# A change to a kernel

A Trainium2 kernel in raw Bass. Each change is traced through the code before it is run; then its result is given, and at the end why.

## The inputs

From the reference program:

~~~python
kernel_name = 'mk_xattn_seq_d1_seqx_r4_64a91f'
~~~

The reference program's inputs, by name, type and shape:

~~~text
x: float32 [16, 112, 320]
ctx_2048: float32 [16, 375, 512]
fside_S_0: float32 [112]
L0_xattn_W_q: float32 [320, 320]
L0_xattn_W_k: float32 [512, 320]
L0_xattn_W_v: float32 [512, 320]
L0_xattn_W_k_ip: float32 [512, 320]
L0_xattn_W_v_ip: float32 [512, 320]
L0_xattn_W_out: float32 [320, 320]
L0_xattn_b_out: float32 [320]
~~~

## The kernel

This version passes the check below. Parts that the changes do not touch are left out, as marked.

~~~python
import concourse.bass as bass
from concourse import mybir
from concourse.alu_op_type import AluOpType as ALU
from contextlib import ExitStack
F32 = mybir.dt.float32
F16 = mybir.dt.float16
ACT = mybir.ActivationFunctionType
AX = mybir.AxisListType
B, S, C = 16, 112, 320
T, E = 375, 512
NIP = 4
TX = T - NIP
H = 20
DH = C // H
P = 128
EC = E // P
CC = (C + P - 1) // P
# ... lines 18 to 20 left out
TROWS = [min(TC, TX - i * TC) for i in range(NT)]
VW = DH + 1 + NIP
NB = 18
# ... lines 24 to 29 left out
META = 1 + NIP
EPS = 1e-12
SEM_SCALE = 0.5
W_UP = 64.0
G_DOWN = 1.0 / 64.0
Q_SCALE = DH ** -0.5
# ... lines 36 to 43 stand in the diff
NL = 4
WHOLE = (PIECE_Q, PIECES_K[-1], PIECE_TURN_G)
MAKE_STEP, TAKE_STEP = {}, {}
# ... lines 47 to 50 left out
NX = EC + 1
PIECES_TEXT, PIECE_X = tuple(range(EC)), EC
SPLIT_STEP = {2: 0, 4: 1, 7: 2, 9: 3, 11: 4}
POOL_LATER = 2
POOL_PIECES = (2, 3, PIECE_X)
DVE_PIECES = tuple(k for k in range(NX) if k not in POOL_PIECES)
# ... lines 57 to 75 left out
T_PAD = NT * P
K_PITCH = T_PAD
OWN_ROW, EXTRA_ROW, ROW_STEP = (0, 1, 4, 5), (2, 3, 6, 7), 8
def part(a, k):
# ... lines 80 to 87 left out
def place(a, k):
    return START_ORDER.index(k) if a.n == 0 else k
def channels(j):
    return P if j < CC - 1 else CR
class Batch:
    def __init__(self, n, odd, pair):
        self.n, self.odd, self.pair = n, odd, pair
    def next(self):
        return Batch(self.n + 1, 1 - self.odd, self.pair + self.odd)
    def last(self):
        return Batch(self.n - 1, 1 - self.odd, self.pair - (1 - self.odd))
def build(nc, x, x_t, ctx_t, ip, ip_t, mask, w_q, w_k, w_v, w_k_ip, w_v_ip, w_out, b_out, out):
# ... lines 100 to 105 left out
    with stack:
        def sb(name, shape, dt=F32):
            return stack.enter_context(nc.sbuf_tensor(name, shape, dt))
        def ps(name, shape):
            return stack.enter_context(nc.psum_tensor(name, shape, F32))
        def sem(name):
            return stack.enter_context(nc.semaphore(name))
        ident = sb("ident", [P, P])
# ... lines 114 to 117 left out
        wq_sb = sb("wq_sb", [P, CC, CC * P])
        wo_sb = sb("wo_sb", [P, CC, C])
        wq_hi = sb("wq_hi", [P, CC, CC * P], F16)
        wq_lo = sb("wq_lo", [P, CC, CC * P], F16)
        wo_hi = sb("wo_hi", [P, CC, C], F16)
        wo_lo = sb("wo_lo", [P, CC, C], F16)
        w_raw = sb("w_raw", [P, EC, 4, C])
        w_hi = sb("w_hi", [P, EC, 2, C], F16)
        w_lo = sb("w_lo", [P, EC, 2, C], F16)
        wk_last = sb("wk_last", [P, EC, 2, CR], F16)
        ip_rows = sb("ip_rows", [B * NIP, E])
        ip_sq = sb("ip_sq", [B * NIP, E])
        ip_norm = sb("ip_norm", [B * NIP, 4])
        minus_half = sb("minus_half", [P, H])
        ip_diag = sb("ip_diag", [B * NIP, B * NIP])
        ip_inv = sb("ip_inv", [S, NIP, B])
# ... lines 134 to 139 stand in the diff
        x_sb = [sb(f"x_sb{i}", [S, C]) for i in range(2)]
        xt_sb = [sb(f"xt_sb{i}", [P, CC, S]) for i in range(2)]
        x_bias = [sb(f"x_bias{i}", [S, C]) for i in range(2)]
        text_hi = [sb(f"text_hi{i}", [P, EC, T_PAD], F16) for i in range(2)]
        text_lo = [sb(f"text_lo{i}", [P, EC, T_PAD], F16) for i in range(2)]
        x_hi = sb("x_hi", [P, CC, S], F16)
        x_lo = sb("x_lo", [P, CC, S], F16)
        k_hi = sb("k_hi", [P, CC, K_PITCH], F16)
# ... lines 148 to 152 left out
        q_st = [sb(f"q_st{i}", [P, NB, P], F16) for i in range(2)]
# ... lines 154 to 171 left out
        fexp = sb("fexp", [S, H, NIP])
        fprob = sb("fprob", [S, H, NIP])
        fprob_T = sb("fprob_T", [H * NIP, S])
        text_out = sb("text_out", [S, C])
# ... lines 176 to 178 left out
        out_sb = sb("out_sb", [S, C])
        ps_score = [ps(f"ps_score{i}", [P, 512]) for i in range(2)]
        ps_pT = ps("ps_pT", [P, 512])
        ps_gram = [ps(f"ps_gram{i}", [P, 512]) for i in range(2)]
# ... lines 183 to 188 stand in the diff
        s_xt = [sem(f"s_xt{i}") for i in range(2)]
        s_ctx0 = [sem(f"s_ctx0_{e}") for e in range(EC)]
        s_vip_out, s_vip_in = sem("s_vip_out"), sem("s_vip_in")
        s_kst = [sem(f"s_kst{i}") for i in range(2)]
        s_qst = [sem(f"s_qst{i}") for i in range(2)]
        s_first = sem("s_first")
        s_k_out, s_q_out = ([sem(f"s_{n}_out{i}") for i in range(2)] for n in "kq")
        s_move_out, s_moved, s_store = sem("s_move_out"), sem("s_moved"), sem("s_store")
        s_zero, s_const, s_stack, s_wsplit_hi, s_wsplit_lo = (sem(n) for n in ("s_zero", "s_const", "s_stack", "s_wsplit_hi", "s_wsplit_lo"))
        s_wk_last = sem("s_wk_last")
        s_pool_set, s_fill, s_ipsq, s_ipdiag = sem("s_pool_set"), sem("s_fill"), sem("s_ipsq"), sem("s_ipdiag")
        s_setup_pe, s_setup_ev = sem("s_setup_pe"), sem("s_setup_ev")
        s_prep, s_prep_hi, s_prep_lo, s_part_lo = sem("s_prep"), sem("s_prep_hi"), sem("s_prep_lo"), sem("s_part_lo")
        s_split_hi, s_split_lo, s_split_pool = sem("s_split_hi"), sem("s_split_lo"), sem("s_split_pool")
        s_xbias, s_kip = sem("s_xbias"), sem("s_kip")
        s_score, s_low, s_prob = sem("s_score"), sem("s_low"), sem("s_prob")
        s_ip_score = sem("s_ip_score")
        s_pT, s_pT_hi, s_pT_lo = sem("s_pT"), sem("s_pT_hi"), sem("s_pT_lo")
        s_prob_16, s_dual = sem("s_prob_16"), sem("s_dual")
        s_gram, s_val, s_quad, s_half = sem("s_gram"), sem("s_val"), sem("s_quad"), sem("s_half")
        s_early = sem("s_early")
        s_vals, s_chain, s_soft, s_rn = sem("s_vals"), sem("s_chain"), sem("s_soft"), sem("s_rn")
        s_fin_exp, s_attn_hi = sem("s_fin_exp"), sem("s_attn_hi")
        s_text_out, s_fin, s_fin_ev = sem("s_text_out"), sem("s_fin"), sem("s_fin_ev")
        SETUP_BANKS = (ps_prep[0], ps_gram[0], ps_gram[1])
        block = stack.enter_context(nc.Block())
        def reached(eng, s, value):
            if not (isinstance(value, int) and value <= 0):
                eng.wait_ge(s, value)
# ... lines 218 to 221 left out
        def load_rows(eng, dst, src, s):
            eng.dma_start(dst[:, 0:CC - 1, 0:C], src[0:(CC - 1) * P, :].rearrange("(c p) n -> p c n", p=P)).then_inc(s, 16)
            eng.dma_start(dst[0:CR, CC - 1, 0:C], src[(CC - 1) * P:C, :]).then_inc(s, 16)
        def load_context_weight(eng, i):
            eng.dma_start(w_raw[:, :, i, :], (w_k, w_v, w_k_ip, w_v_ip)[i].rearrange("(c p) n -> p c n", p=P)).then_inc(s_w[i], 16)
        def q_to_dram(eng, a, hl):
            eng.dma_start(q_bounce[a.odd, hl].rearrange("(c p) s -> p c s", p=P), (q_hi, q_lo)[hl][:, :, :]).then_inc(s_q_out[hl], 16)
        def k_to_dram(eng, a, hl, c0=0, c1=CC):
            eng.dma_start(k_bounce[a.odd, hl, c0 * P:c1 * P].rearrange("(c p) t -> p c t", p=P), (k_hi, k_lo)[hl][:, c0:c1, :]).then_inc(s_k_out[hl], 16)
        def stack_q(eng, a, term, s):
            src, p0 = q_bounce[a.odd, term // 2], OWN_ROW[term]
            eng.dma_start(q_st[a.odd][p0:P:ROW_STEP, :, 0:S], src[0:NB * DH].rearrange("(t p) s -> p t s", p=DH)).then_inc(s, 16)
        def stack_q_extra(eng, a, term, e, s):
            p0, c0 = EXTRA_ROW[term], (NB + e) * DH - (CC - 1) * P
            eng.dma_start(q_st[a.odd][p0:P:ROW_STEP, e * XP:(e + 1) * XP, S:P],
                          (q_hi, q_lo)[term // 2][c0:c0 + DH, CC - 1, :].rearrange("p (j c) -> p j c", c=XR)).then_inc(s, 16)
        def stack_k(eng, a, term, s, t0=0, t1=NB):
            src, p0 = k_bounce[a.odd, term % 2], OWN_ROW[term]
            eng.dma_start(k_st[a.odd][p0:P:ROW_STEP, t0:t1, :], src[t0 * DH:t1 * DH].rearrange("(t p) s -> p t s", p=DH)).then_inc(s, 16)
        def stack_k_extra(eng, a, term, e, s):
            p0, c0 = EXTRA_ROW[term], (NB + e) * DH - (CC - 1) * P
            eng.dma_start(k_st[a.odd][p0:P:ROW_STEP, e * XP:(e + 1) * XP, :],
                          (k_hi, k_lo)[term % 2][c0:c0 + DH, CC - 1, :].unsqueeze(1).to_broadcast([DH, XP, K_PITCH])).then_inc(s, 16)
# ... lines 245 to 252 left out
        def _(sp):
            def load_ctx(a):
                sp.wait_ge(s_split_hi, NX * (a.n - 1) + PIECES_TEXT[-1] + 1)
                sp.wait_ge(s_split_lo, len(DVE_PIECES) * a.n)
                sp.wait_ge(s_split_pool, len(POOL_PIECES) * a.n - 1)
                sp.dma_start(ctx_sb[:, :, :], ctx_t[a.n, :, :].rearrange("(c p) t -> p c t", p=P)).then_inc(s_ctx, 16)
            def load_xt(a):
                reached(sp, s_split_hi, NX * (a.n - 1))
                reached(sp, s_split_pool, len(POOL_PIECES) * (a.n - 1))
                sp.dma_start(xt_sb[a.odd][:, 0:CC - 1, :], x_t[a.n, 0:(CC - 1) * P, :].rearrange("(c p) s -> p c s", p=P)).then_inc(s_xt[a.odd], 16)
                sp.dma_start(xt_sb[a.odd][0:CR, CC - 1, :], x_t[a.n, (CC - 1) * P:C, :]).then_inc(s_xt[a.odd], 16)
# ... lines 264 to 266 left out
            def bounce_q(a):
                if a.n >= 2:
                    sp.wait_ge(s_qst[a.odd], stacked_q(a.last().last()))
                sp.wait_ge(s_prep_hi, NM * a.n + place(a, PIECE_Q) + 1)
                q_to_dram(sp, a, 0)
                sp.wait_ge(s_prep_lo, NM * a.n + place(a, PIECE_Q) + 1)
                q_to_dram(sp, a, 1)
            def bring_q_extra(a, e, s):
                reached(sp, s_score, NB * (a.n - 1))
                sp.wait_ge(s_stack, 1)
                sp.wait_ge(s_prep_lo, NM * a.n + place(a, PIECE_Q) + 1)
                for term in range(4):
                    stack_q_extra(sp, a, term, e, s)
            def bring_q(a):
                for hl in range(2):
                    sp.wait_ge(s_q_out[hl], 16 * (a.n + 1))
                    for term in (2 * hl, 2 * hl + 1):
                        stack_q(sp, a, term, s_qst[a.odd])
            def bring_k_extra(a, e, s):
# ... lines 286 to 288 left out
                sp.wait_ge(s_prep_hi, NM * a.n + place(a, PIECES_K[-1]) + 1)
                sp.wait_ge(s_prep_lo, NM * a.n + place(a, PIECES_K[-1]) + 1)
                for term in (0, 2, 1, 3):
                    stack_k_extra(sp, a, term, e, s)
            def bounce_k(a, last, c0=0, c1=CC):
                if a.n >= 2:
                    sp.wait_ge(s_kst[a.odd], stacked_k(a.last().last()))
                sp.wait_ge(s_prep_hi, NM * a.n + place(a, last) + 1)
                k_to_dram(sp, a, 0, c0, c1)
                sp.wait_ge(s_prep_lo, NM * a.n + place(a, last) + 1)
                k_to_dram(sp, a, 1, c0, c1)
            def bring_k(a, s, t0=0, t1=NB, stores=2):
                for hl in range(2):
                    sp.wait_ge(s_k_out[hl], 16 * (a.n + stores))
                    for term in (hl, 2 + hl):
                        stack_k(sp, a, term, s, t0, t1)
# ... lines 305 to 310 left out
                sp.dma_start(meta_bounce.rearrange("e j p w -> p (e j) w"), meta[b.odd][S:P, 0:NBX, :]).then_inc(s_move_out, 16)
            def move_rows(b):
                sp.wait_ge(s_move_out, 32 * (b.n + 1))
# ... lines 314 to 320 stand in the diff
                sp.wait_ge(s_pool_set, 2)
                vip_view = scratch.rearrange("(n b) c -> n b c", n=NIP)
                for h in range(h0, h1):
                    sp.dma_start(vip_diag[h * NIP:(h + 1) * NIP, :, h * DH:(h + 1) * DH],
# ... lines 325 to 337 stand in the diff
            load_xt(Batch(1, 1, 0))
            load_ctx(Batch(1, 1, 0))
            sp.wait_ge(s_kip, 1)
# ... lines 341 to 349 stand in the diff
            load_rows(sp, wo_sb, w_out, s_wo)
            load_x(start)
# ... lines 352 to 382 left out
        def _(pool):
            for x_ in xt_sb:
                nc.gpsimd.memset(x_[:, CC - 1, :], 0.0)
            nc.gpsimd.memset(wq_sb[:, 0:CC - 1, C:CC * P], 0.0)
            for w_ in (wq_sb, wo_sb):
                last = nc.gpsimd.memset(w_[:, CC - 1, :], 0.0)
            last.then_inc(s_zero, 1)
            nc.gpsimd.memset(ident[:, :], 0.0).then_inc(s_fill, 1)
            pool.wait_ge(s_fill, 1)
            nc.gpsimd.affine_select(out=ident[:, :], in_=ident[:, :], compare_op=ALU.not_equal, fill=1.0,
# ... lines 393 to 398 stand in the diff
            for t_ in (pT_hi, pT_lo):
                nc.gpsimd.memset(t_[:, :, :, S:S_PAD], 0.0)
            for t_ in (kip_hi, kip_lo):
                nc.gpsimd.memset(t_[:, CC - 1, :, :], 0.0)
            nc.gpsimd.memset(ident_16[:, :], 0.0).then_inc(s_fill, 1)
# ... lines 404 to 410 stand in the diff
            nc.gpsimd.memset(attn[:, C:CC * P], 0.0)
            nc.gpsimd.memset(prob[:, :, TX:T], 0.0)
# ... lines 413 to 427 stand in the diff
            def residual(a):
                pool.wait_ge(s_x[a.odd], 16 * (a.pair + 1))
# ... lines 430 to 433 left out
            def batch_k_ip(a):
                pool.wait_ge(s_kst[1 - a.odd], stacked_k(a.last()))
                if a.n == 1:
                    pool.wait_ge(s_first, 2 * FIRST)
                for k_, ip in ((k_hi, kip_hi), (k_lo, kip_lo)):
                    last = nc.gpsimd.tensor_copy(k_[:, :, TX:T], ip[:, :, :, bass.ds(a.n, 1)].rearrange("p c n a -> p c (n a)"))
                last.then_inc(s_kip, 1)
            pool.wait_ge(s_ipsq, 1)
            pool.wait_ge(s_pool_set, 1)
            nc.gpsimd.tensor_tensor(ip_norm[:, 2:3], ip_norm[:, 1:2], minus_half[0:B * NIP, 0:1], ALU.pow).then_inc(s_pool_set, 1)
# ... lines 444 to 453 stand in the diff
                pool.wait_ge(s_prob_16, g + 1)
                reached(pool, s_quad, g - 1)
                nc.gpsimd.tensor_tensor(dual[0:r, t % 2, :], prob[0:r, g % 4, 0:TX], prob_16[0:r, t % 2, :], ALU.subtract).then_inc(s_dual, 1)
# ... lines 457 to 483 left out
            def body(b, prepare, turning, finishing):
                for t in range(NB):
# ... lines 486 to 498 left out
                    if turning and SPLIT_STEP.get(t - POOL_LATER) in POOL_PIECES:
                        split_lo(b.next().next(), SPLIT_STEP[t - POOL_LATER])
            def tail(b):
                for step in range(TEXT_OUT_STEP + 1):
                    end(b.last(), step)
# ... lines 504 to 518 stand in the diff
                part = range(half0 * EC // 2, half1 * EC // 2)
                if half0 == 0:
                    reached(pe, s_prep_lo, NM * a.n + place(a, k) + 1 - len(banks))
                    reached(pe, s_fin_ev, NF * (a.n - 2) + sum(step <= at for step in FINISH_STEP))
                if (k == PIECE_Q or k in PIECES_K and a.n) and half0 == 0:
# ... lines 524 to 530 stand in the diff
                    j = PIECES_K.index(k)
# ... lines 532 to 538 stand in the diff
                        for e in part:
                            nc.tensor.matmul(bank[:, 0:TX], wk_last[:, e, :, :].rearrange("p a c -> p (a c)"), text[0][:, e, 0:TX],
                                             start=(e == 0), stop=(e == EC - 1), skip_group_check=True)
                            last = nc.tensor.matmul(bank[:, 0:TX], wk_last[:, e, :, :].rearrange("p a c -> p (a c)"), text[1][:, e, 0:TX],
                                                    start=False, stop=(e == EC - 1), skip_group_check=True)
                elif k == PIECE_Q:
                    for j in range(CC):
                        last = split3(bank[:, j * S:(j + 1) * S], lambda h_, c: (wq_hi, wq_lo)[h_][:, c, j * P:(j + 1) * P],
                                      lambda h_, c: (x_hi, x_lo)[h_][:, c, :], CC)
                elif k in PIECES_G:
                    i = PIECES_G.index(k)
                    m, n0 = TROWS[i], i * TC
                    hi, lo = text
                    if k == PIECE_TURN_G and half0 == 0:
                        g, blocks = gram_hi[a.odd], bank[:, TURNED_G:G_DIAG].bitcast(F16)
# ... lines 554 to 563 stand in the diff
                            last = nc.tensor.matmul(bank[:, c:T - n0], l[:, e, n0:n0 + P], r_[:, e, n0 + c:T],
                                                    start=(e == 0 and term == 0), stop=(e == EC - 1 and term == 2), skip_group_check=True)
                else:
                    i = PIECES_V.index(k)
                    m, n0 = TROWS[i], i * TC
                    last = split3(bank[:, 0:C], lambda h_, e: text[h_][:, e, n0:n0 + P],
                                  lambda h_, e: w[h_][:, e, 1, :], EC, part)
                if half1 == 2:
                    last.then_inc(s_prep, 1)
            def scores(b, t):
                g = NB * b.n + t
                if t == 0:
                    if b.n == 0:
                        pe.wait_ge(s_first, 2 * FIRST)
                if t == (0 if b.n else XP):
                    pe.wait_ge(s_kst[b.odd], stacked_k(b))
                    pe.wait_ge(s_qst[b.odd], stacked_q(b))
# ... lines 581 to 591 left out
            def products(b, t):
# ... lines 593 to 600 left out
                def gram_part(i):
                    hi = pT_hi[0:TROWS[i], t % 2, i, :]
# ... lines 603 to 625 left out
            def finish(f, k, made):
                bank = ps_prep[(k + 1) % 2]
                pe.wait_ge(s_prep_lo, made)
                reached(pe, s_fin_ev, NF * f.n + k)
                if k == 0:
                    pe.wait_ge(s_soft, SOFT * (f.n + 1))
                    last = nc.tensor.transpose(bank[0:H * NIP, 0:S], fprob[:, :, :].rearrange("s h n -> s (h n)"), ident[0:S, 0:S])
                elif k == 1:
                    pe.wait_ge(s_vip_in, 16 * H)
                    last = nc.tensor.matmul(bank[0:S, 0:C], fprob_T[:, :], vip_diag[:, f.n, :] if isinstance(f.n, int)
                                            else vip_diag[:, bass.ds(f.n, 1), :].rearrange("p a c -> p (a c)"), start=True, stop=True)
                elif k == 2:
# ... lines 638 to 677 stand in the diff
                last = nc.tensor.matmul(ps_prep[1][0:64, 64:64 + C], ip_T[:, e, :], w_raw[:, e, 3, :], start=(e == 0), stop=(e == EC - 1))
            last.then_inc(s_setup_pe, 1)
            transposes(start, 0)
# ... lines 681 to 703 left out
        def _(act):
            def split_hi(a, k, first=False):
# ... lines 706 to 717 left out
                last.then_inc(s_split_hi, 1)
            def make_hi(a, k, banks=ps_prep):
                bank = banks[place(a, k) % len(banks)]
                act.wait_ge(s_prep, NM * a.n + place(a, k) + 1)
                if k in PIECES_K:
                    j = PIECES_K.index(k)
                    if k == PIECES_K[-1]:
                        reached(act, s_kst[1 - a.odd], stacked_k(a.last()))
                        reached(act, s_first, 2 * FIRST if a.n == 1 else 0)
                    m = channels(j)
                    last = nc.scalar.activation(k_hi[0:m, j, 0:TX], bank[0:m, 0:TX], ACT.Copy, scale=1.0 / W_UP)
                elif k == PIECE_Q:
                    reached(act, s_qst[1 - a.odd], stacked_q(a.last()))
                    reached(act, s_first, 2 * FIRST if a.n == 1 else 0)
                    last = nc.scalar.activation(q_hi[:, :, :], bank[:, 0:CC * S].rearrange("p (c s) -> p c s", s=S),
                                                ACT.Copy, scale=-Q_SCALE / W_UP)
                elif k in PIECES_G:
                    i = PIECES_G.index(k)
                    m, n0 = TROWS[i], i * TC
                    if i == 0:
                        reached(act, s_val, NB * (a.n - 1))
                    if k == PIECE_TURN_G:
                        nc.scalar.activation(gram_hi[a.odd][:, 1, 0:TC], bank[0:TC, TURNED_G:G_DIAG].bitcast(F16)[:, 0:TC], ACT.Copy)
                    nc.scalar.activation(gram_hi[a.odd][0:m, i, n0:TX], bank[0:m, 0:TX - n0], ACT.Copy, scale=G_DOWN)
                    if i < NT - 1:
                        nc.scalar.activation(gram_2hi[0:m, i, n0 + m:TX], bank[0:m, m:TX - n0], ACT.Copy, scale=2 * G_DOWN)
                    last = nc.scalar.activation(val[a.odd][0:m, i, :, DH + 1:VW],
                                                bank[0:m, TX - n0:T - n0].unsqueeze(1).to_broadcast([m, H, NIP]), ACT.Copy, scale=G_DOWN)
                else:
                    i = PIECES_V.index(k)
                    m = TROWS[i]
                    last = nc.scalar.activation(val[a.odd][0:m, i, :, 0:DH], bank[0:m, 0:C].rearrange("p (h d) -> p h d", d=DH),
                                                ACT.Copy, scale=1.0 / W_UP)
                last.then_inc(s_prep_hi, 1)
            def exps(b, t):
# ... lines 753 to 755 left out
                nc.scalar.activation(prob[0:r, g % 4, 0:TX], ps_score[t % 2][0:r, 0:TX], ACT.Exp, bias=low[0:r, g % 4:g % 4 + 1],
                                     scale=-1.0).then_inc(s_prob, 1)
                if t == 0:
                    reached(act, s_soft, SOFT * (b.n - 2) + SOFT_ARGS)
                nc.scalar.activation(meta[b.odd][0:r, t, 1:META], ps_score[t % 2][0:r, TX:T], ACT.Copy).then_inc(s_ip_score, 1)
            def probs_hi(b, t):
# ... lines 762 to 764 left out
                nc.scalar.activation(pT_hi[:, t % 2, :, 0:r], ps_pT[0:TC, 0:NT * r].rearrange("p (c s) -> p c s", s=r), ACT.Copy).then_inc(s_pT_hi, 1)
            def halve(b, t):
# ... lines 767 to 769 left out
                nc.scalar.activation(prob_16[0:r, t % 2, :], prob[0:r, g % 4, 0:TX], ACT.Copy, scale=0.5).then_inc(s_prob_16, 1)
            def half_out(b, n):
# ... lines 772 to 776 left out
                nc.scalar.activation(raw[0:r, t0:t1, 0:w], ps_val[0:r, 0:(t1 - t0) * BW].rearrange("p (t w) -> p t w", w=BW)[:, :, 0:w],
                                     ACT.Copy).then_inc(s_half, 1)
# ... lines 779 to 782 left out
            def attn_out(f):
                act.wait_ge(s_fin, NF * f.n + 3)
                nc.scalar.activation(attn_hi[:, :, :].rearrange("p c s -> p (c s)"), ps_prep[1][:, 0:CC * S], ACT.Copy).then_inc(s_attn_hi, 1)
            def store(f):
                act.wait_ge(s_fin_ev, NF * (f.n + 1))
                act.dma_start(out[f.n, :, :], out_sb[:, :]).then_inc(s_store, 16)
            start = Batch(0, 0, 0)
            def split_weight(hi, raw, s, loads):
# ... lines 791 to 819 stand in the diff
            make_hi(start, PIECES_V[1], SETUP_BANKS)
            exps(start, 0)
            exps(start, 1)
            make_hi(start, PIECES_V[2], SETUP_BANKS)
# ... lines 824 to 854 left out
            def tail(b):
# ... lines 856 to 858 left out
                act.wait_ge(s_store, 16 * B)
            all_batches(body, tail)
        @block.vector
        def _(dve):
            def low_part(out_, psum, scale, hi):
                return nc.vector.scalar_tensor_tensor(out=out_, in0=psum, scalar=scale, in1=hi, op0=ALU.mult, op1=ALU.subtract)
            def add_part(io, psum, scale):
                return nc.vector.scalar_tensor_tensor(out=io, in0=psum, scalar=scale, in1=io, op0=ALU.mult, op1=ALU.add)
            def split_lo(a, k):
                dve.wait_ge(s_split_hi, NX * a.n + k + 1)
                if k in PIECES_TEXT:
                    hi, lo = (t[a.odd][:, k, 0:T] for t in (text_hi, text_lo))
                    last = nc.vector.tensor_tensor(lo, ctx_sb[:, k, :], hi, ALU.subtract)
                else:
                    last = nc.vector.tensor_tensor(x_lo[:, :, :], xt_sb[a.odd][:, :, :], x_hi[:, :, :], ALU.subtract)
                last.then_inc(s_split_pool if k in POOL_PIECES else s_split_lo, 1)
            def make_lo(a, k, banks=ps_prep):
                bank = banks[place(a, k) % len(banks)]
                dve.wait_ge(s_prep_hi, NM * a.n + place(a, k) + 1)
                if k in PIECES_K:
                    j = PIECES_K.index(k)
                    m = channels(j)
                    if k == PIECES_K[-1]:
                        reached(dve, s_kst[1 - a.odd], stacked_k(a.last()))
                        reached(dve, s_first, 2 * FIRST if a.n == 1 else 0)
                    last = low_part(k_lo[0:m, j, 0:TX], bank[0:m, 0:TX], 1.0 / W_UP, k_hi[0:m, j, 0:TX])
                    if k == PIECES_K[-1]:
                        last.then_inc(s_part_lo, 1)
                        dve.wait_ge(s_part_lo, part(a, k))
                        last = add_part(k_lo[0:m, j, 0:TX], bank[m:2 * m, 0:TX], 1.0 / W_UP)
                elif k == PIECE_Q:
                    reached(dve, s_qst[1 - a.odd], stacked_q(a.last()))
                    reached(dve, s_first, 2 * FIRST if a.n == 1 else 0)
                    last = low_part(q_lo[:, :, :], bank[:, 0:CC * S].rearrange("p (c s) -> p c s", s=S), -Q_SCALE / W_UP, q_hi[:, :, :])
                elif k in PIECES_G:
                    i = PIECES_G.index(k)
                    m, n0 = TROWS[i], i * TC
                    if i == 0:
                        reached(dve, s_val, NB * (a.n - 1))
                    g, gl, v = gram_hi[a.odd], gram_lo[a.odd], val[a.odd]
                    low_part(gl[0:m, i, n0:n0 + m], bank[0:m, 0:m], G_DOWN, g[0:m, i, n0:n0 + m]).then_inc(s_part_lo, 1)
                    if i < NT - 1:
                        low_part(gl[0:m, i, n0 + m:TX], bank[0:m, m:TX - n0], 2 * G_DOWN, gram_2hi[0:m, i, n0 + m:TX])
                    low_part(v[0:m, i, :, VW + DH + 1:2 * VW],
                             bank[0:m, TX - n0:T - n0].unsqueeze(1).to_broadcast([m, H, NIP]), G_DOWN, v[0:m, i, :, DH + 1:VW])
                    if k == PIECE_TURN_G:
                        nc.vector.tensor_copy(g[0:m, 2, 0:2 * TC].rearrange("p (i t) -> p i t", t=TC),
                                              bank[0:m, TURNED_G:G_DIAG].bitcast(F16)[:, P:3 * P].rearrange("p (i t) -> p i t", t=P)[:, :, 0:TC])
                    dve.wait_ge(s_part_lo, part(a, k))
                    last = add_part(gl[0:m, i, n0:n0 + m], bank[0:m, G_DIAG:G_DIAG + m], 2 * G_DOWN)
                else:
                    i = PIECES_V.index(k)
                    m = TROWS[i]
                    last = low_part(val[a.odd][0:m, i, :, VW:VW + DH], bank[0:m, 0:C].rearrange("p (h d) -> p h d", d=DH),
                                    1.0 / W_UP, val[a.odd][0:m, i, :, 0:DH])
                last.then_inc(s_prep_lo, 1)
            def minimum(b, t):
# ... lines 916 to 918 left out
                nc.vector.tensor_reduce(low[0:r, g % 4:g % 4 + 1], ps_score[t % 2][0:r, 0:TX], AX.X, ALU.min).then_inc(s_low, 1)
            def probs_lo(b, t):
                g, r = NB * b.n + t, rows(t)
                dve.wait_ge(s_pT_hi, g + 1)
                nc.vector.tensor_tensor(pT_lo[:, t % 2, :, 0:r], ps_pT[0:TC, 0:NT * r].rearrange("p (c s) -> p c s", s=r),
                                        pT_hi[:, t % 2, :, 0:r], ALU.subtract).then_inc(s_pT_lo, 1)
# ... lines 925 to 990 left out
            def finish(f, k):
                bank = ps_prep[(k + 1) % 2]
                dve.wait_ge(s_fin, NF * f.n + k + 1)
                if k == 0:
                    last = nc.vector.tensor_copy(fprob_T[:, :], bank[0:H * NIP, 0:S])
                elif k == 1:
                    dve.wait_ge(s_text_out, f.n + 1)
                    last = nc.vector.tensor_tensor(attn[:, 0:C], bank[0:S, 0:C], text_out[:, :], ALU.add)
                elif k == 2:
                    dve.wait_ge(s_attn_hi, f.n + 1)
                    hi, lo = (t[:, :, :].rearrange("p c s -> p (c s)") for t in (attn_hi, attn_lo))
                    last = nc.vector.tensor_tensor(lo, bank[:, 0:CC * S], hi, ALU.subtract)
                else:
                    reached(dve, s_store, 16 * f.n)
                    last = nc.vector.scalar_tensor_tensor(out=out_sb[:, :], in0=bank[0:S, 0:C], scalar=1.0 / W_UP, in1=x_bias[f.odd][:, :],
# ... lines 1006 to 1038 stand in the diff
                                           op0=ALU.mult, op1=ALU.add, accum_out=ip_norm[:, 0:1]).then_inc(s_chain, 1)
            dve.wait_ge(s_chain, 1)
            nc.vector.tensor_scalar(ip_norm[:, 1:2], ip_norm[:, 0:1], EPS * EPS, None, ALU.max).then_inc(s_ipsq, 1)
            make_lo(start, PIECES_G[2], SETUP_BANKS)
# ... lines 1043 to 1045 left out
            nc.vector.tensor_scalar(ip_diag[:, :], ident[0:64, 0:64], ip_norm[:, 3:4], None, ALU.mult).then_inc(s_ipdiag, 1)
            for k in PIECES_V[:2]:
                make_lo(start, k, SETUP_BANKS)
            minimum(start, 0)
            minimum(start, 1)
# ... lines 1051 to 1057 stand in the diff
            minimum(start, 2)
            def body(b, prepare, turning, finishing):
                later = 0 if prepare else SOFT_LATER
                def softly(t, place):
                    if finishing and (t - later, place) in SOFT_AT:
                        soft(b.last(), SOFT_AT[t - later, place])
                for t in range(NB):
# ... lines 1065 to 1072 left out
                        probs_lo(b.next(), 0)
                    if prepare and t in TAKE_STEP:
                        make_lo(b.next(), TAKE_STEP[t])
# ... lines 1076 to 1082 stand in the diff
                    if turning and SPLIT_STEP.get(t) in DVE_PIECES:
                        split_lo(b.next().next(), SPLIT_STEP[t])
                    for k in range(SOFT_NORMS):
# ... lines 1086 to 1113 left out
~~~

## The check

Each version is built for the chip and then run in the instruction-level simulator with its race detector on. The run must end, and the outputs must be finite and agree with the reference within bounds. A version can fail by a data race, a semaphore race, a deadlock, NaN or inf, wrong values, a read of memory that it has not written, or a refusal by the build. The simulator fills memory that was never written with NaN and refuses most reads of bytes that still belong to an earlier tile.

## Change 1, to the kernel above

~~~diff
--- before.py
+++ after.py
@@ -36,8 +36,8 @@
 NM = 10
 PIECE_Q, PIECES_K, PIECES_V, PIECES_G = 0, (2, 3, 1), (5, 7, 8), (4, 6, 9)
 PIECE_TURN_G = PIECES_G[-1]
-START_ORDER = (*PIECES_G[:2], PIECES_K[2], PIECES_K[0], PIECE_Q, PIECES_K[1], PIECES_G[2], *PIECES_V)
-WARM_UP, STAY_WARM = 9, 8
+START_ORDER = (PIECES_K[0], PIECES_K[2], PIECE_Q, PIECES_K[1], *PIECES_G, *PIECES_V)
+WARM_UP, STAY_WARM = 6, 2
 WO_STEP, FIRST_K_IP_STEP = 10, 3
 TURNED_G = 160
 G_DIAG = 384
@@ -134,6 +134,7 @@
         ip_T = sb("ip_T", [P, EC, B * NIP])
         kip_hi = sb("kip_hi", [P, CC, NIP, B], F16)
         kip_lo = sb("kip_lo", [P, CC, NIP, B], F16)
+        kip_rows = sb("kip_rows", [B * NIP, C])
         vip_rows = sb("vip_rows", [B * NIP, C])
         vip_diag = sb("vip_diag", [H * NIP, B, C])
         ctx_sb = sb("ctx_sb", [P, EC, T])
@@ -183,6 +184,8 @@
         ps_val = ps("ps_val", [P, 512])
         ps_prep = [ps(f"ps_prep{i}", [P, 512]) for i in range(2)]
         s_w = [sem(f"s_w{i}") for i in range(4)]
+        s_wk0 = [sem(f"s_wk0_{e}") for e in range(EC)]
+        s_wk_hi, s_wk_lo = sem("s_wk_hi"), sem("s_wk_lo")
         s_wq, s_wo, s_ip, s_ip_t = sem("s_wq"), sem("s_wo"), sem("s_ip"), sem("s_ip_t")
         s_small = sem("s_small")
         s_ctx, s_x = sem("s_ctx"), [sem(f"s_x{i}") for i in range(2)]
@@ -314,7 +317,7 @@
                 sp.dma_start(raw[0:S, NB:H, 0:2 * VW], raw_bounce.rearrange("e j p w -> (j p) e w")).then_inc(s_moved, 16)
                 sp.dma_start(meta[b.odd][0:S, NB:H, :], meta_bounce.rearrange("e j p w -> (j p) e w")).then_inc(s_moved, 16)
             def bring_v_ip():
-                sp.wait_ge(s_setup_ev, 4)
+                sp.wait_ge(s_setup_ev, 5)
                 sp.dma_start(scratch[:, :], vip_rows[:, :]).then_inc(s_vip_out, 16)
             def spread_v_ip(h0, h1):
                 sp.wait_ge(s_vip_out, 16)
@@ -325,13 +328,13 @@
                                  vip_view[:, :, h * DH:(h + 1) * DH]).then_inc(s_vip_in, 16)
             start = Batch(0, 0, 0)
             for e in range(EC):
+                sp.dma_start(w_raw[:, e, 0, :], w_k[e * P:(e + 1) * P, :]).then_inc(s_wk0[e], 16)
                 sp.dma_start(ctx_sb[:, e, :], ctx_t[0, e * P:(e + 1) * P, :]).then_inc(s_ctx0[e], 16)
-            load_context_weight(sp, 0)
-            sp.dma_start(ip_T[:, :, :], ip_t.rearrange("(c p) n -> p c n", p=P)).then_inc(s_ip_t, 16)
-            load_context_weight(sp, 2)
             sp.wait_ge(s_zero, 1)
             load_xt(start)
             load_rows(sp, wq_sb, w_q, s_wq)
+            sp.dma_start(ip_T[:, :, :], ip_t.rearrange("(c p) n -> p c n", p=P)).then_inc(s_ip_t, 16)
+            load_context_weight(sp, 2)
             load_context_weight(sp, 1)
             load_context_weight(sp, 3)
             sp.dma_start(ip_rows[:, :], ip[:, :]).then_inc(s_ip, 16)
@@ -341,9 +344,10 @@
             bounce_k(start, PIECES_K[0], 0, 1)
             bring_k_extra(start, 0, s_first)
             bring_k(start, s_first, 0, XP, stores=1)
+            bring_q_extra(start, 0, s_first)
+            bounce_k(start, PIECES_K[1], 1, CC)
+            bring_q_extra(start, 1, s_qst[0])
             bring_k_extra(start, 1, s_kst[0])
-            bring_q_extra(start, 1, s_qst[0])
-            bounce_k(start, PIECES_K[1], 1, CC)
             bring_k(start, s_kst[0], XP, NB)
             sp.dma_start(bias_sb[:, :], b_out.partition_broadcast(S)).then_inc(s_small, 16)
             sp.dma_start(mask_sb[:, :], mask.rearrange("(s a) -> s a", a=1)).then_inc(s_small, 16)
@@ -393,6 +397,17 @@
                                     base=0, pattern=[[-1, P]], channel_multiplier=1).then_inc(s_const, 1)
             for t_ in (*text_hi, *text_lo):
                 nc.gpsimd.memset(t_[:, :, T:T_PAD], 0.0)
+            nc.gpsimd.memset(q_st[0][:, :, :], 0.0)
+            def split_lo(a, k):
+                pool.wait_ge(s_split_hi, NX * a.n + k + 1)
+                if k in PIECES_TEXT:
+                    hi, lo = (t[a.odd][:, k, 0:T] for t in (text_hi, text_lo))
+                    last = nc.gpsimd.tensor_tensor(lo, ctx_sb[:, k, :], hi, ALU.subtract)
+                else:
+                    last = nc.gpsimd.tensor_tensor(x_lo[:, :, :], xt_sb[a.odd][:, :, :], x_hi[:, :, :], ALU.subtract)
+                last.then_inc(s_split_pool, 1)
+            for k in POOL_PIECES[:-1]:
+                split_lo(Batch(0, 0, 0), k)
             for k_ in (k_hi, k_lo):
                 nc.gpsimd.memset(k_[:, CC - 1, :], 0.0)
                 nc.gpsimd.memset(k_[:, 0:CC - 1, T:K_PITCH], 0.0)
@@ -404,7 +419,6 @@
             pool.wait_ge(s_fill, 2)
             nc.gpsimd.affine_select(out=ident_16[:, :], in_=ident_16[:, :], compare_op=ALU.not_equal, fill=1.0,
                                     base=0, pattern=[[-1, P]], channel_multiplier=1).then_inc(s_const, 1)
-            nc.gpsimd.memset(q_st[0][:, :, :], 0.0)
             nc.gpsimd.memset(k_st[0][:, NBX:NB, :], 0.0).then_inc(s_stack, 1)
             nc.gpsimd.memset(minus_half[:, :], -0.5)
             nc.gpsimd.memset(ones[:, :], 1.0)
@@ -413,15 +427,6 @@
             for v in val:
                 nc.gpsimd.memset(v[:, :, :, DH:DH + 1], 1.0)
                 nc.gpsimd.memset(v[:, :, :, VW + DH:VW + DH + 1], 0.0)
-            def split_lo(a, k):
-                pool.wait_ge(s_split_hi, NX * a.n + k + 1)
-                if k in PIECES_TEXT:
-                    hi, lo = (t[a.odd][:, k, 0:T] for t in (text_hi, text_lo))
-                    last = nc.gpsimd.tensor_tensor(lo, ctx_sb[:, k, :], hi, ALU.subtract)
-                else:
-                    last = nc.gpsimd.tensor_tensor(x_lo[:, :, :], xt_sb[a.odd][:, :, :], x_hi[:, :, :], ALU.subtract)
-                last.then_inc(s_split_pool, 1)
-            pool.wait_ge(s_prep, 1)
             split_lo(Batch(0, 0, 0), PIECE_X)
             nc.gpsimd.memset(q_st[1][:, :, :], 0.0)
             nc.gpsimd.memset(vip_diag[:, :, :], 0.0).then_inc(s_pool_set, 1)
@@ -444,10 +449,12 @@
             for k in POOL_PIECES:
                 split_lo(Batch(1, 1, 0), k)
             def clear_rows():
-                pool.wait_ge(s_wsplit_hi, 3)
-                pool.wait_ge(s_wsplit_lo, 3)
+                pool.wait_ge(s_wk_hi, EC)
+                pool.wait_ge(s_wk_lo, EC)
+                pool.wait_ge(s_wsplit_hi, 2)
+                pool.wait_ge(s_wsplit_lo, 2)
                 pool.wait_ge(s_wk_last, 2)
-                pool.wait_ge(s_setup_pe, 2)
+                pool.wait_ge(s_setup_pe, 3)
                 nc.gpsimd.memset(k_st[1][:, NBX:NB, :], 0.0).then_inc(s_stack, 1)
             def duals(b, t):
                 g, r = NB * b.n + t, rows(t)
@@ -504,15 +511,26 @@
             all_batches(body, tail)
         @block.tensor
         def _(pe):
-            def split3(dst, parts_l, parts_r, chunks, part=None):
+            def stay_warm(n):
+                for _ in range(n):
+                    nc.tensor.transpose(ps_val[:, 0:P], ident[:, :], ident[:, :])
+            def split3(dst, parts_l, parts_r, chunks, part=None, first=False):
                 n, total = 0, 3 * chunks
                 for c in range(chunks):
+                    if first:
+                        own = [d for d in range(c + 1) if d in DVE_PIECES]
+                        pe.wait_ge(s_wk_lo, c + 1)
+                        pe.wait_ge(s_split_lo, len(own))
+                        reached(pe, s_split_pool, c + 1 - len(own))
                     for a, b_ in ((0, 0), (0, 1), (1, 0)):
                         if part is None or c in part:
                             last = nc.tensor.matmul(dst, parts_l(a, c), parts_r(b_, c), start=(n == 0), stop=(n == total - 1))
                         n += 1
+                    if first and c < chunks - 1:
+                        stay_warm(STAY_WARM)
                 return last
             w = (w_hi, w_lo)
+            start = Batch(0, 0, 0)
             def make(a, k, banks=ps_prep, half0=0, half1=2, at=0):
                 bank = banks[place(a, k) % len(banks)]
                 text = (text_hi[a.odd], text_lo[a.odd])
@@ -524,7 +542,7 @@
                     pe.wait_ge(s_split_pool, len(POOL_PIECES) * (a.n + 1))
                     pe.wait_ge(s_split_lo, len(DVE_PIECES) * (a.n + 1))
                 if a.n == 1 and place(a, k) == 1 and half0 == 0:
-                    pe.wait_ge(s_setup_ev, 4)
+                    pe.wait_ge(s_setup_ev, 5)
                 if k == PIECE_TURN_G and half0 == 0:
                     pe.wait_ge(s_prep_hi, NM * a.n + place(a, PIECES_G[1]) + 1)
                 if k in PIECES_K:
@@ -532,7 +550,7 @@
                     m = channels(j)
                     if j < CC - 1:
                         last = split3(bank[:, 0:TX], lambda h_, e: w[h_][:, e, 0, j * P:(j + 1) * P],
-                                      lambda h_, e: text[h_][:, e, 0:TX], EC, part)
+                                      lambda h_, e: text[h_][:, e, 0:TX], EC, part, place(start, k) == 0 and a.n == 0)
                     else:
                         if isinstance(a.n, int) and a.n == 0:
                             pe.wait_ge(s_wk_last, 2)
@@ -554,10 +572,6 @@
                         for n, (r0, c0) in enumerate(((0, 1), (0, 2), (1, 2))):
                             nc.tensor.transpose(blocks[0:TROWS[c0], n * P:n * P + TC], g[:, r0, c0 * TC:c0 * TC + TROWS[c0]], ident_16[0:TC, 0:TC])
                     for e in part:
-                        if a.n == 0 and i == 0:
-                            own = [d for d in range(e + 1) if d in DVE_PIECES]
-                            pe.wait_ge(s_split_lo, len(own))
-                            reached(pe, s_split_pool, e + 1 - len(own))
                         nc.tensor.matmul(bank[:, G_DIAG:G_DIAG + m], hi[:, e, n0:n0 + P], lo[:, e, n0:n0 + m],
                                          start=(e == 0), stop=(e == EC - 1), skip_group_check=True)
                         for term, l, r_, c in ((0, hi, hi, 0), (1, hi, lo, m), (2, lo, hi, m)):
@@ -638,40 +652,38 @@
                     for c in range(CC):
                         last = nc.tensor.transpose(bank[:, c * S:(c + 1) * S], attn[:, c * P:(c + 1) * P], ident[0:S, 0:S])
                 else:
-                    pe.wait_ge(s_wsplit_lo, 4)
+                    pe.wait_ge(s_wsplit_lo, 3)
                     last = split3(bank[0:S, 0:C], lambda h_, c: (attn_hi, attn_lo)[h_][:, c, :],
                                   lambda h_, c: (wo_hi, wo_lo)[h_][:, c, :], CC)
                 last.then_inc(s_fin, 1)
-            start = Batch(0, 0, 0)
             pe.wait_ge(s_const, 1)
-            for _ in range(WARM_UP):
-                nc.tensor.transpose(ps_val[:, 0:P], ident[:, :], ident[:, :])
-            pe.wait_ge(s_const, 2)
-            for k in PIECES_G[:2]:
+            stay_warm(WARM_UP)
+            for k in (PIECES_K[0], PIECES_K[2]):
                 make(start, k, SETUP_BANKS)
-            for _ in range(STAY_WARM):
-                nc.tensor.transpose(ps_val[:, 0:P], ident[:, :], ident[:, :])
             pe.wait_ge(s_ip_t, 16)
             pe.wait_ge(s_w[2], 16)
-            for j in range(CC):
-                for e in range(EC):
-                    last = nc.tensor.matmul(ps_prep[1][0:channels(j), j * 64:(j + 1) * 64], w_raw[:, e, 2, j * P:j * P + channels(j)],
-                                            ip_T[:, e, :], start=(e == 0), stop=(e == EC - 1))
+            for e in range(EC):
+                last = nc.tensor.matmul(ps_prep[1][0:B * NIP, 0:C], ip_T[:, e, :], w_raw[:, e, 2, :], start=(e == 0), stop=(e == EC - 1))
             last.then_inc(s_setup_pe, 1)
             pe.wait_ge(s_wsplit_lo, 1)
-            for k in (PIECES_K[2], PIECES_K[0]):
+            make(start, PIECE_Q, SETUP_BANKS)
+            pe.wait_ge(s_setup_ev, 1)
+            for j in range(CC):
+                last = nc.tensor.transpose(ps_prep[1][0:channels(j), C + j * 64:C + (j + 1) * 64], kip_rows[:, j * P:j * P + channels(j)],
+                                           ident[0:B * NIP, 0:B * NIP])
+            last.then_inc(s_setup_pe, 1)
+            make(start, PIECES_K[1], SETUP_BANKS)
+            pe.wait_ge(s_const, 2)
+            for k in PIECES_G:
                 make(start, k, SETUP_BANKS)
             pe.wait_ge(s_wsplit_lo, 2)
-            for k in (PIECE_Q, PIECES_K[1], PIECES_G[2]):
-                make(start, k, SETUP_BANKS)
-            pe.wait_ge(s_wsplit_lo, 3)
             for k in PIECES_V[:2]:
                 make(start, k, SETUP_BANKS)
             scores(start, 0)
             scores(start, 1)
             make(start, PIECES_V[2], SETUP_BANKS)
             pe.wait_ge(s_ipdiag, 1)
-            pe.wait_ge(s_setup_ev, 2)
+            pe.wait_ge(s_setup_ev, 3)
             nc.tensor.matmul(ps_prep[1][0:S, 0:64], ones[:, :], ip_diag[:, :], start=True, stop=True)
             pe.wait_ge(s_w[3], 16)
             for e in range(EC):
@@ -791,29 +803,28 @@
                 act.wait_ge(s, 16 * loads)
                 nc.scalar.activation(hi, raw, ACT.Copy, scale=W_UP).then_inc(s_wsplit_hi, 1)
             for k in PIECES_TEXT:
+                act.wait_ge(s_wk0[k], 16)
+                nc.scalar.activation(w_hi[:, k, 0, :], w_raw[:, k, 0, :], ACT.Copy, scale=W_UP).then_inc(s_wk_hi, 1)
                 split_hi(start, k, first=True)
-            split_weight(w_hi[:, :, 0, :], w_raw[:, :, 0, :], s_w[0], 1)
             nc.scalar.activation(wk_last[:, :, 0, :], w_raw[:, :, 0, C - CR:C], ACT.Copy, scale=W_UP).then_inc(s_wk_last, 1)
-            for k in PIECES_G[:2]:
-                make_hi(start, k, SETUP_BANKS)
+            make_hi(start, PIECES_K[0], SETUP_BANKS)
+            split_weight(wq_hi[:, :, :], wq_sb[:, :, :], s_wq, 2)
             split_hi(start, PIECE_X)
-            split_weight(wq_hi[:, :, :], wq_sb[:, :, :], s_wq, 2)
+            make_hi(start, PIECES_K[2], SETUP_BANKS)
             split_weight(w_hi[:, :, 1, :], w_raw[:, :, 1, :], s_w[1], 1)
-            for k in (PIECES_K[2], PIECES_K[0], PIECE_Q):
-                make_hi(start, k, SETUP_BANKS)
+            make_hi(start, PIECE_Q, SETUP_BANKS)
             act.wait_ge(s_prep_hi, place(start, PIECE_Q) + 1)
             q_to_dram(act, start, 0)
             act.wait_ge(s_prep_lo, place(start, PIECE_Q) + 1)
             q_to_dram(act, start, 1)
+            make_hi(start, PIECES_K[1], SETUP_BANKS)
+            make_hi(start, PIECES_G[0], SETUP_BANKS)
             act.wait_ge(s_stack, 1)
-            for term in range(4):
-                stack_q_extra(act, start, term, 0, s_first)
-            make_hi(start, PIECES_K[1], SETUP_BANKS)
             for hl in range(2):
                 act.wait_ge(s_q_out[hl], 16)
                 for term in (2 * hl, 2 * hl + 1):
                     stack_q(act, start, term, s_first)
-            make_hi(start, PIECES_G[2], SETUP_BANKS)
+                make_hi(start, PIECES_G[1 + hl], SETUP_BANKS)
             make_hi(start, PIECES_V[0], SETUP_BANKS)
             for k in range(NX):
                 split_hi(Batch(1, 1, 0), k)
@@ -1006,33 +1017,37 @@
                                                           op0=ALU.mult, op1=ALU.add)
                 last.then_inc(s_fin_ev, 1)
             start = Batch(0, 0, 0)
-            for k in PIECES_TEXT:
-                split_lo(start, k)
             def split_weight(n, lo, raw, hi):
                 dve.wait_ge(s_wsplit_hi, n + 1)
                 low_part(lo, raw, W_UP, hi).then_inc(s_wsplit_lo, 1)
-            split_weight(0, w_lo[:, :, 0, :], w_raw[:, :, 0, :], w_hi[:, :, 0, :])
+            for k in PIECES_TEXT:
+                dve.wait_ge(s_wk_hi, k + 1)
+                low_part(w_lo[:, k, 0, :], w_raw[:, k, 0, :], W_UP, w_hi[:, k, 0, :]).then_inc(s_wk_lo, 1)
+                if k in DVE_PIECES:
+                    split_lo(start, k)
             low_part(wk_last[:, :, 1, :], w_raw[:, :, 0, C - CR:C], W_UP, w_hi[:, :, 0, C - CR:C]).then_inc(s_wk_last, 1)
-            for k in PIECES_G[:2]:
-                make_lo(start, k, SETUP_BANKS)
+            make_lo(start, PIECES_K[0], SETUP_BANKS)
+            split_weight(0, wq_lo[:, :, :], wq_sb[:, :, :], wq_hi[:, :, :])
+            make_lo(start, PIECES_K[2], SETUP_BANKS)
             dve.wait_ge(s_setup_pe, 1)
+            nc.vector.tensor_copy(kip_rows[:, :], ps_prep[1][0:B * NIP, 0:C]).then_inc(s_setup_ev, 1)
+            dve.wait_ge(s_setup_pe, 2)
             for m, c0, c1 in ((P, 0, CC - 1), (CR, CC - 1, CC)):
-                last = nc.vector.tensor_copy(kip_hi[0:m, c0:c1, :, :].rearrange("p c n b -> p (c n b)"), ps_prep[1][0:m, c0 * 64:c1 * 64])
+                last = nc.vector.tensor_copy(kip_hi[0:m, c0:c1, :, :].rearrange("p c n b -> p (c n b)"), ps_prep[1][0:m, C + c0 * 64:C + c1 * 64])
             last.then_inc(s_setup_ev, 1)
-            dve.wait_ge(s_setup_ev, 1)
+            dve.wait_ge(s_setup_ev, 2)
             for m, c0, c1 in ((P, 0, CC - 1), (CR, CC - 1, CC)):
-                last = nc.vector.tensor_tensor(kip_lo[0:m, c0:c1, :, :].rearrange("p c n b -> p (c n b)"), ps_prep[1][0:m, c0 * 64:c1 * 64],
+                last = nc.vector.tensor_tensor(kip_lo[0:m, c0:c1, :, :].rearrange("p c n b -> p (c n b)"), ps_prep[1][0:m, C + c0 * 64:C + c1 * 64],
                                                kip_hi[0:m, c0:c1, :, :].rearrange("p c n b -> p (c n b)"), ALU.subtract)
             last.then_inc(s_setup_ev, 1)
-            dve.wait_ge(s_setup_ev, 2)
+            dve.wait_ge(s_setup_ev, 3)
             for k_, ip_ in ((k_hi, kip_hi), (k_lo, kip_lo)):
                 last = nc.vector.tensor_copy(k_[:, :, TX:T], ip_[:, :, :, 0])
             last.then_inc(s_kip, 1)
-            split_weight(1, wq_lo[:, :, :], wq_sb[:, :, :], wq_hi[:, :, :])
-            for k in (PIECES_K[2], PIECES_K[0]):
-                make_lo(start, k, SETUP_BANKS)
-            split_weight(2, w_lo[:, :, 1, :], w_raw[:, :, 1, :], w_hi[:, :, 1, :])
-            for k in (PIECE_Q, PIECES_K[1]):
+            make_lo(start, PIECE_Q, SETUP_BANKS)
+            split_weight(1, w_lo[:, :, 1, :], w_raw[:, :, 1, :], w_hi[:, :, 1, :])
+            make_lo(start, PIECES_K[1], SETUP_BANKS)
+            for k in PIECES_G[:2]:
                 make_lo(start, k, SETUP_BANKS)
             dve.wait_ge(s_ip, 16)
             nc.vector.tensor_tensor_reduce(out=ip_sq[:, :], in0=ip_rows[:, :], in1=ip_rows[:, :], scale=1.0, scalar=0.0,
@@ -1051,7 +1066,7 @@
             for k in DVE_PIECES:
                 split_lo(Batch(1, 1, 0), k)
             make_lo(start, PIECES_V[2], SETUP_BANKS)
-            dve.wait_ge(s_setup_pe, 2)
+            dve.wait_ge(s_setup_pe, 3)
             nc.vector.tensor_copy(ip_inv[:, :, :].rearrange("s n b -> s (n b)"), ps_prep[1][0:S, 0:64]).then_inc(s_setup_ev, 1)
             nc.vector.tensor_copy(vip_rows[:, :], ps_prep[1][0:64, 64:64 + C]).then_inc(s_setup_ev, 1)
             probs_lo(start, 0)
@@ -1076,7 +1091,7 @@
                     if finishing and t in FINISH_STEP:
                         finish(b.last(), FINISH_STEP[t])
                     if b.n == 0 and t == WO_STEP:
-                        split_weight(3, wo_lo[:, :, :], wo_sb[:, :, :], wo_hi[:, :, :])
+                        split_weight(2, wo_lo[:, :, :], wo_sb[:, :, :], wo_hi[:, :, :])
                     softly(t, 1)
                     quadratic(b, t)
                     softly(t, 2)
~~~

### Trace

1. Hunks in order.
 - Constants: START_ORDER becomes (2, 1, 0, 3, 4, 6, 9, 5, 7, 8); WARM_UP 6, STAY_WARM 2.
 - New SBUF `kip_rows` [64, 320] fp32; new semaphores `s_wk0[e]`, `s_wk_hi`, `s_wk_lo`.
 - SP: bring_v_ip waits `s_setup_ev` 5; w_k loads per chunk; ip_T and w_k_ip load later; the q-extra stacking for e=0 moves from ACT to SP.
 - Pool: memset of `q_st[0]` and the splits of pieces 2 and 3 move in front of the k_hi/k_lo memsets; `pool.wait_ge(s_prep, 1)` goes; clear_rows gets new counts.
 - PE: stay_warm into ps_val, split3 with `first`, new setup order, `s_const` 2 waited later, ip keys as rows plus three transposes in ps_prep[1].
 - ACT and DVE: w_k split per chunk, make_hi/make_lo in the new order, wsplit indices shifted by one, kip_rows copy.

2. Places and banks. SETUP_BANKS has three entries. K0 (place 0) is ps_prep[0], K2 (1) ps_gram[0], Q (2) ps_gram[1], K1 (3) ps_prep[0], G 4, 5, 6, V 7, 8, 9. PE makes K0, K2, Q, K1, G, G, G, V, V, V. ACT's make_hi and DVE's make_lo run in the same order, so `s_prep`, `s_prep_hi` and `s_prep_lo` step by place. Bank reuse at place 3 waits `s_prep_lo` >= 1, which is K0's low part. Counts agree.

3. K0 with `first`. At c=0 PE waits s_wk_lo 1, s_split_lo 1; c=1: 2 and 2; c=2: s_wk_lo 3, s_split_lo 2, s_split_pool 1; c=3: 4, 2, 2. DVE_PIECES is (0, 1), and Pool splits 2 and 3 after s_split_hi 3 and 4. ACT raises s_wk_hi and s_split_hi in turn for each k after s_wk0[k] and s_ctx0. Every operand of a chunk has been written. The two transposes between chunks go to ps_val, another bank, so by the Trainium skill (PSUM page) their clear of has_written leaves ps_prep[0] alone.

4. ip keys. Matmul out ps_prep[1][0:64, 0:320], lhsT ip_T [128, 64], rhs 320 columns: one bank. DVE waits s_setup_pe 1, copies, s_setup_ev 1. PE waits that before transposing into columns 320 to 511, which ends exactly at 512. DVE then waits s_setup_pe 2; kip_lo gives s_setup_ev 3, which PE waits before the `ones` matmul. No bank conflict; the last two evacuations give 4 and 5, matching both waits for 5. Row order (n b) is unchanged by the transpose.

5. Weight split counts. ACT: wq is s_wsplit_hi 1, w_v 2, wo 3. DVE: n=0 waits 1, n=1 waits 2, n=2 waits 3. PE waits s_wsplit_lo 1 before Q, 2 before V, 3 in finish. clear_rows waits 2 plus the four-chunk counts and s_setup_pe 3, the last w_raw reader. Consistent.

6. Deadlock question. SP's loads up to w_v_ip wait only s_zero. ACT needs wq before make_hi(K2), but PE's K2 does not need ACT's make_hi. Pool's X split needs s_split_hi 5, which ACT gives after wq. SP waits s_kip, which DVE gives after PE's transposes; those need Q, and Q needs the X split. No cycle. SP's q extra waits s_stack, which Pool gives unconditionally after ident_16.

7. The Pool reorder and removed orderings. Pool zero-fills regions other engines write later:
 `nc.gpsimd.memset(k_[:, CC - 1, :], 0.0)` for k_hi and k_lo, all 128 partitions of chunk 2;
 `nc.gpsimd.memset(t_[:, CC - 1, :, :], 0.0)` for kip.
Before the change PE did `pe.wait_ge(s_const, 2)` ahead of any make. The second s_const increment follows those memsets on Pool, so every s_prep, and through it ACT and DVE, came after them. Now that wait stands after `make(start, PIECES_K[1], SETUP_BANKS)`.

8. Are the kip fills still ordered? DVE writes kip_hi after s_setup_pe 2, whose transposes follow make(Q). Q waits `s_split_pool` >= 3, the X split, which Pool issues after all these memsets. That path closes it.

9. Is the fill of k_hi chunk 2 still ordered against make_hi(K2)? K2 has j = 2, m = 64: ACT writes `k_hi[0:64, 2, 0:371]`. It waits `s_prep` >= 2. PE's K2 waited s_wk_last 2 (ACT and DVE) and, through K0, s_const 1, s_wk_lo 4, s_split_lo 2 and s_split_pool 2. s_split_pool 2 is Pool's split of piece 3, and the k_ memsets come after that split in Pool's program. s_const 1 is earlier still. The printed waits before it on ACT are s_wk0, s_prep 1 and s_wq; wq and xt need s_zero, Pool's first signal. The guards `reached(act, s_kst...)` and `s_first` are zero for batch 0. Nothing printed carries the memset's completion to ACT. Part of split_hi's body is left out, and nothing printed shows it waiting on a later Pool signal.

10. DVE has the same gap: make_lo(K2) writes `k_lo[0:64, 2, 0:371]` by low_part and then add_part, after s_prep_hi 2. Its route leads back to the same PE and ACT waits, while Pool's memset of k_lo comes even later. It precedes DVE's waits for s_setup_pe 1 and 2. If a memset lands late, it wipes the last 64 key channels; whatever the timing, the pair is unordered.

11. K0 against the fills: it writes chunk 0, columns 0 to 370, while the memset takes columns 375 on. Disjoint. The DRAM bounce of chunk 0 reads the padding, but SP waits s_kip first, which follows the X split. K1 comes after Q, so it is ordered too. The q_st[0] fill is guarded by s_stack, waited before both q-extra stacking on SP and stack_q on ACT.

12. Weighing. Semaphore counts, banks, shapes and data layout hold. The fault met first is the write of k_hi chunk 2 by ACT, and of k_lo by DVE, beside Pool's zero-fill of the same bytes; the moved `s_const` 2 wait was what ordered them. The race detector should report it on any schedule, ahead of a value comparison. Forecast: a data race.

Verdict before the run: it fails with a data race (chance of passing: 7 in 100).

### Result

The version failed with a data race.

~~~text
RaceCondition: Single-core race (core 0)
WRITE(k_hi) without proper synchronization with prior op WRITE(k_hi) which is Pool instruction #20, but this WRITE is only synchronized with Pool instructions through #19.
Prior Instruction I-1275 :  PL Memset out=[dt.float16@k_hi_set+768:[[1152, 128], [1, 384]]] mode=Const constant=0 
Current Instruction I-12287 : ACT Activation wait:S[s_prep]>=2 out=[dt.float16@k_hi_set+768:[[1152, 64], [1, 371]]] in=[dt.float32@ps_gram0_set:[[512, 64], [1, 371]], 0, 0.015625, 0] func=ActivationFunctionType.Copy  update:S[s_prep_hi]++1
~~~

## Trying a fix

Steps 9 and 10 found this. Pool #20 is the `k_hi` chunk 2 memset (offset 768); ACT's `s_prep` >= 2 reaches only #19, which fits piece 3's split. The repair puts both chunk 2 fills, `k_hi` and `k_lo`, before that split, keeping its early place and the late `s_const` wait.

~~~diff
--- before.py
+++ after.py
@@ -399,4 +399,6 @@
                 nc.gpsimd.memset(t_[:, :, T:T_PAD], 0.0)
             nc.gpsimd.memset(q_st[0][:, :, :], 0.0)
+            for k_ in (k_hi, k_lo):
+                nc.gpsimd.memset(k_[:, CC - 1, :], 0.0)
             def split_lo(a, k):
                 pool.wait_ge(s_split_hi, NX * a.n + k + 1)
@@ -410,5 +412,4 @@
                 split_lo(Batch(0, 0, 0), k)
             for k_ in (k_hi, k_lo):
-                nc.gpsimd.memset(k_[:, CC - 1, :], 0.0)
                 nc.gpsimd.memset(k_[:, 0:CC - 1, T:K_PITCH], 0.0)
             for t_ in (pT_hi, pT_lo):
~~~

K0 on PE waits `s_split_pool` >= 2, whose increment now follows both chunk 2 fills; K2's `s_prep` carries that to ACT, and `s_prep_hi` to DVE. The padding fill stays late, but `s_kip`, reached after the X split, precedes its readers. No count, wait or allocation changes, and the moved fills wait on nothing, so no deadlock is added. The remaining risk is a second fault hidden behind the first, above all in left-out lines such as `part` or aliased buffers. Chance of passing: 83 in 100.

The patched version passed the check.

The run confirms that the named race is gone and that no other one shows in this order; the patched version was not run on a chip. The patch cures the fault: the patched version really orders both chunk 2 fills before their writers. It gives up a little of the change, since both fills now stand ahead of Pool's splits of pieces 2 and 3. A `pe.wait_ge(s_const, 2)` between K0 and K2 is another place to mend it, untried. Neither moved fill was tested alone.

## Why change 1 failed

The rule that decides comes from the message and the code: a signal from an earlier Pool instruction does not cover a later one. A fill is ordered before a writer elsewhere where the writer's waits lead back to the fill's own signal or to one of a later compute instruction on its engine.

In the kernel before the change, `pe.wait_ge(s_const, 2)` ahead of every make protected the pair.

A chip could be harmed too: the Trainium skill's architecture page calls unsynchronised access to the same memory a real hazard, and a late fill would zero the high parts of the last 64 key channels. Not run there.

The trace in hindsight. Step 9 decided it, and the result confirms its pair. Its remark on `split_hi` touched left-out lines; the message shows that nothing there ordered the pair.

Step 10's `k_lo` pair is not named by the message. By the printed code it has the same gap, so it is a likely second race. The patched version does not have it, since both chunk 2 fills now precede the splits.

Step 11 also decides the patch: it is why the padding fill could stay where it was. SP waits `s_kip`, which follows the X split, before it bounces chunk 0.

The unchanged waits of the patched version support the counts in steps 2 to 6. Step 1 is loose in one place. Before the change the splits of pieces 2 and 3 for batch 0 ran on DVE, in its `for k in PIECES_TEXT:` loop, so they move to Pool from another engine and not only forward within Pool's program. Step 6 is wrong in one word: Pool does not give `s_stack` unconditionally, since after the change its waits for `s_split_hi` 3 and 4 come first. ACT's printed waits before those signals are for input loads alone, so the step's finding of no cycle stands.

To carry over. When a wait is moved later, or an instruction that signals is moved ahead of buffer fills on its engine, list every fill the old signal covered and check that each first writer or reader of those bytes elsewhere still waits, directly or through other engines, on that fill's own signal or on that of a later compute instruction or drain of its engine.
